# A change to a kernel

A Trainium2 kernel in Tile for eight cores. Each change is traced through the code before it is run; then its result is given, and at the end why.

## The inputs

From the reference program:

~~~python
kernel_name = 'mk_xattn_ffn_d1_seqx_r4_3e3110'
~~~

The reference program's inputs, by name, type and shape, before any split over the cores:

~~~text
x: bfloat16 [1, 2048, 256]
ctx_1024: bfloat16 [1, 1601, 256]
L0_xattn_Wq: bfloat16 [256, 256]
L0_xattn_bq: bfloat16 [256]
L0_xattn_Wk: bfloat16 [256, 256]
L0_xattn_bk: bfloat16 [256]
L0_xattn_Wv: bfloat16 [256, 256]
L0_xattn_bv: bfloat16 [256]
L0_xattn_Wo: bfloat16 [256, 256]
L0_xattn_bo: bfloat16 [256]
L0_ffn_W_in: bfloat16 [256, 1024]
L0_ffn_b_in: bfloat16 [1024]
L0_ffn_W_out: bfloat16 [1024, 256]
L0_ffn_b_out: bfloat16 [256]
~~~

## The kernel

This version passes the check below.

~~~python
import numpy as np
import ml_dtypes
from concourse import bass, bass_isa, library_config, mybir
from concourse.libnrt import PhysicalAddress
from concourse.replica_groups import get_dma_mask_from_physical, logical_to_physical_core_id
F32 = mybir.dt.float32
F32R = mybir.dt.float32r
BF = mybir.dt.bfloat16
ALU = mybir.AluOpType
ACT = mybir.ActivationFunctionType
AX = mybir.AxisListType
I16 = mybir.dt.int16
L=2048
def slot_freqs(s):
    if s:
        return [(s+128*k,kind,2.0) for k in range(16) for kind in (0,1)]
    o=[(128*k,0,1.0 if k in(0,8) else 2.0) for k in range(9)]+[(128*k,1,2.0) for k in range(1,8)]
    return o+[(64+128*k,kind,2.0) for k in range(8) for kind in (0,1)]
def make_tables():
    t1=np.arange(128); t2=np.arange(16)
    F1=np.zeros((128,128)); F1inv=np.zeros((128,128))
    for s in range(64):
        if s==0:
            F1[:,0]=1; F1[:,1]=(-1.0)**t1
            F1inv[0]=1; F1inv[1]=(-1.0)**t1
        else:
            F1[:,2*s]=np.cos(2*np.pi*s*t1/128); F1[:,2*s+1]=-np.sin(2*np.pi*s*t1/128)
            F1inv[2*s]=np.cos(2*np.pi*s*t1/128); F1inv[2*s+1]=-np.sin(2*np.pi*s*t1/128)
    G=np.zeros((8,128,2,2,128))
    TA=np.zeros((8,128,2,2,16))
    CT=np.zeros((8,128,2,2,128))
    AB=np.zeros((8,128,2,2,2,16))
    G1=np.zeros((8,128,2,2,8,8)); G2=np.zeros((8,128,2,2,8,8))
    tau1=np.arange(16); tau2=np.arange(128)
    for r in range(8):
        for g in range(2):
            for sl in range(4):
                s=8*r+4*g+sl
                for i,(f,kind,c) in enumerate(slot_freqs(s)):
                    p=32*sl+i
                    w=2*np.pi*f/L
                    for R in range(8):
                        for tp in range(2):
                            th=w*(2*R+tp)
                            k0=16*R+8*g+2*sl
                            if s==0:
                                comp=0 if f%128==0 else 1
                                G[r,k0+comp,g,tp,p]=np.cos(th) if kind==0 else -np.sin(th)
                            elif kind==0:
                                G[r,k0,g,tp,p]=np.cos(th); G[r,k0+1,g,tp,p]=np.sin(th)
                            else:
                                G[r,k0,g,tp,p]=-np.sin(th); G[r,k0+1,g,tp,p]=np.cos(th)
                    CT[r,p,g,0]=np.cos(w*tau2); CT[r,p,g,1]=np.sin(w*tau2)
                    C=np.cos(128*w*tau1); S=np.sin(128*w*tau1)
                    cc=c/L/256
                    if kind==0:
                        TA[r,p,g,0]=cc*C; TA[r,p,g,1]=-cc*S
                    else:
                        sg=1.0 if f<1024 else -1.0
                        TA[r,p,g,0]=sg*cc*S; TA[r,p,g,1]=sg*cc*C
                    AB[r,p,g,0,0]=C; AB[r,p,g,0,1]=-S
                    AB[r,p,g,1,0]=S; AB[r,p,g,1,1]=C
                    for R in range(8):
                        for lp in range(2):
                            th=w*(2*R+lp); ct,st=np.cos(th)*c/L,np.sin(th)*c/L
                            re1,re2=(ct,-st) if kind==0 else (-st,-ct)
                            im1,im2=(st,ct) if kind==0 else (ct,-st)
                            if s==0:
                                comp=0 if f%128==0 else 1
                                G1[r,p,g,lp,R,2*sl+comp]=re1; G2[r,p,g,lp,R,2*sl+comp]=re2
                            else:
                                G1[r,p,g,lp,R,2*sl]=re1; G2[r,p,g,lp,R,2*sl]=re2
                                G1[r,p,g,lp,R,2*sl+1]=im1; G2[r,p,g,lp,R,2*sl+1]=im2
    return F1,F1inv,G,TA,CT,AB,G1,G2
def r11(a):
    u = np.ascontiguousarray(np.asarray(a, np.float32)).view(np.uint32)
    u = (u + np.uint32(0x7FF) + ((u >> np.uint32(12)) & np.uint32(1))) & np.uint32(0xFFFFF000)
    return u.view(np.float32)
def input_shard_spec():
    return {
        "L0_ffn_W_in": (None, ("core_a", "core_b", "hbm")),
        "L0_ffn_W_out": (("core_a", "core_b", "hbm"), None),
    }
def kernel(tc, ins, outs):
    nc = tc.nc
    F1, F1inv, G, TA, CT, ABT, G1, G2 = make_tables()
    bf = lambda a: np.ascontiguousarray(a, dtype=np.float32).astype(ml_dtypes.bfloat16)
    c_f1 = nc.inline_tensor(r11(F1), name="c_f1")
    sel = np.tile(np.eye(16, dtype=np.float32), (8, 1))
    c_id = nc.inline_tensor(np.concatenate([np.eye(128, dtype=np.float32), sel], 1), name="c_id")
    F1invp = F1inv.reshape(8, 2, 8, 128).transpose(1, 0, 2, 3).reshape(128, 128)
    c_f1inv = nc.inline_tensor(bf(F1invp), name="c_f1inv")
    rows = np.zeros((8, 3, 128), np.float32)
    rows[0, 0] = F1[100]
    rows[:, 1:] = F1[:100].sum(0)
    rows[0, 1] += F1[100]
    c_f1r = nc.inline_tensor(r11(rows[:, 0]), name="c_f1r")
    hi = bf(rows.reshape(8, 384))
    lo = bf(rows.reshape(8, 384) - hi.astype(np.float32))
    c_row = nc.inline_tensor(np.stack([hi, lo], 1), name="c_row")
    Gv = G.reshape(8, 8, 2, 8, 2, 2, 128)
    Gn = np.stack([Gv[:, :, g, :, g] for g in range(2)], 0)
    Gn = Gn.transpose(1, 4, 2, 3, 0, 5).reshape(8, 128, 256)
    c_g = nc.inline_tensor(r11(Gn), name="c_g")
    c_pf = nc.inline_tensor(
        np.concatenate(
            [r11(CT.reshape(8, 128, 512)), TA.reshape(8, 128, 64), ABT.reshape(8, 128, 128)], 2
        ).astype(np.float32),
        name="c_pf",
    )
    WC = CT.transpose(0, 4, 2, 3, 1).reshape(8, 128, 512)
    c_pb = nc.inline_tensor(
        bf(np.concatenate([WC, G1.reshape(8, 128, 256), G2.reshape(8, 128, 256)], 2)), name="c_pb"
    )
    x, ctx, out = ins["x"], ins["ctx_1024"], outs[0]
    w = lambda n: ins["L0_xattn_" + n]
    ff = lambda n: ins["L0_ffn_" + n]
    pid = nc.sync.partition_id()
    with (
        tc.sbuf_pool(name="sb", bufs=1) as sb,
        tc.psum_pool(name="psw", bufs=1) as psw,
    ):
        T = lambda shape, dt, name: sb.tile(shape, dt, name=name)
        xt = T([128, 2, 256], BF, "xt")
        ct = T([128, 2, 256], BF, "ct")
        f1 = T([128, 128], F32R, "f1")
        g_r = T([128, 2, 128], F32R, "g_r")
        pf = T([128, 704], F32R, "pf")
        pb = T([128, 1024], BF, "pb")
        cid = T([128, 144], F32, "cid")
        f1inv = T([128, 128], BF, "f1inv")
        wq = T([128, 2, 256], BF, "wq")
        wk = T([128, 2, 256], BF, "wk")
        wv = T([128, 2, 256], BF, "wv")
        wo = T([128, 2, 256], BF, "wo")
        wi = T([128, 2, 128], BF, "wi")
        wu = T([128, 256], BF, "wu")
        f1k = T([101, 128], F32R, "f1k")
        prow = T([2, 3, 128], BF, "prow")
        brow = T([2, 3, 256], BF, "brow")
        binr = T([8, 128], BF, "binr")
        bo_b = T([128, 256], BF, "bo_b")
        bout_b = T([128, 256], BF, "bout_b")
        dk = T([128, 2, 256], F32R, "dk")
        dq = T([128, 2, 256], F32R, "dq")
        dv = T([128, 2, 258], BF, "dv")
        dw = T([128, 8, 512], BF, "dw")
        dc = T([128, 128], F32, "dc")
        da = T([128, 2, 258], BF, "da")
        dm1 = T([128, 8], F32, "dm1")
        dm2 = T([128, 8], F32, "dm2")
        do = T([128, 8, 2, 256], BF, "do")
        ident, sel16 = cid[:, 0:128], cid[:, 128:144]
        ct_r = pf[:, 0:512].rearrange("p (g x t) -> p g x t", g=2, x=2)
        ta = pf[:, 512:576].bitcast(F32).rearrange("p (g f) -> p g f", g=2)
        abt = pf[:, 576:704].bitcast(F32).rearrange("p (g a f) -> p g a f", g=2, a=2)
        wc = pb[:, 0:512].rearrange("t (g x p) -> t g x p", g=2, x=2)
        g1 = pb[:, 512:768].rearrange("p (g f) -> p g f", g=2)
        g2 = pb[:, 768:1024].rearrange("p (g f) -> p g f", g=2)
        eps = T([128, 1], F32, "eps")
        scr = T([128, 8], F32, "scr")
        orow = T([1, 128], BF, "orow")
        ones_f = T([128, 128], F32, "ones_f")
        q15 = T([128, 8], F32, "q15")
        heat = T([128, 512], BF, "heat")
        nc.vector.memset(eps[:], 1e-5)
        nc.vector.memset(heat[:], 0.0)
        with tc.manual_schedule(), tc.collective(
            replica_groups=[list(range(8))],
            shared_outs=[dk[:], dq[:], dv[:], dw[:], dc[:], da[:], dm1[:], dm2[:], do[:]],
            sems=16,
        ) as cc:
            sems = iter(list(cc.sems))
            def send(dst, src, **kw):
                sem = next(sems)
                inc = cc.remote_dma_broadcast_einops(dst, src, remote_sem=sem, **kw)
                cc.wait_inc(sem, inc, acquire=[dst])
            E1 = dict(rearrange="R (S g p) c -> S (R p) g c", sizes={"g": 2, "p": 8})
            V, A, PE, PO = nc.vector, nc.scalar, nc.tensor, nc.gpsimd
            mm = PE.matmul
            def warm(n):
                for _ in range(n):
                    mm(p_heat[:], lhsT=heat[:, 0:128], rhs=heat[:], start=True, stop=True)
            dyn = lambda t: t[bass.ds(pid, 1), :, :].rearrange("o p f -> (o p) f")
            wld = lambda n: w(n).rearrange("(k p) c -> p k c", p=128)
            xv = x.rearrange("o (p s) c -> p (o s c)", s=16)
            cv = ctx[0, 0:1600, :].rearrange("(p s) c -> p (s c)", s=16)
            nc.sync.dma_start(out=xt[:].rearrange("p a c -> p (a c)"), in_=xv[:, bass.ds(pid * 512, 512)])
            nc.sync.dma_start(out=ct[0:100, :, :].rearrange("p a c -> p (a c)"), in_=cv[:, bass.ds(pid * 512, 512)])
            nc.sync.dma_start(out=f1k[100:101, :].bitcast(F32), in_=c_f1r[bass.ds(pid, 1), :])
            nc.sync.dma_start(
                out=prow[:].rearrange("o a f -> o (a f)"),
                in_=c_row[bass.ds(pid, 1), :, :].rearrange("o p f -> (o p) f"),
            )
            nc.sync.dma_start(out=g_r[:].rearrange("p g f -> p (g f)").bitcast(F32), in_=dyn(c_g))
            nc.sync.dma_start(out=wv[:], in_=wld("Wv"))
            nc.sync.dma_start(out=wo[:], in_=wld("Wo"))
            nc.sync.dma_start(out=wi[:], in_=ff("W_in").rearrange("(k p) c -> p k c", p=128))
            nc.sync.dma_start(out=wu[:], in_=ff("W_out")[:, :])
            nc.sync.dma_start(out=pf[:].bitcast(F32), in_=dyn(c_pf))
            nc.scalar.dma_start(out=f1[:].bitcast(F32), in_=c_f1[:, :])
            nc.scalar.dma_start(out=f1k[0:100, :].bitcast(F32), in_=c_f1[0:100, :])
            nc.scalar.dma_start(out=cid[:], in_=c_id[:, :])
            nc.scalar.dma_start(out=wk[:], in_=wld("Wk"))
            nc.scalar.dma_start(out=wq[:], in_=wld("Wq"))
            PO.dma_start(out=ct[100:101, 0, :], in_=ctx[0, 1600:1601, :])
            for i, n in ((1, "bk"), (0, "bq")):
                PO.dma_start(out=brow[:, i, :], in_=w(n)[:].partition_broadcast(2))
            PO.dma_start(out=brow[:, 2, :], in_=w("bv")[:].partition_broadcast(2))
            V.memset(orow[:], 0.0)
            V.memset(orow[:, 0:1], 128.0)
            V.memset(ones_f[:], 1.0)
            V.memset(q15[:], 1.0 / 32767.0)
            A.activation(scr[:, 0:1], eps[:], ACT.Sqrt)
            p_heat = psw.tile([128, 512], F32, name="p_heat")
            warm(10)
            st = T([128, 2, 6], F32, "st")
            mv = T([128, 2, 2], F32, "mv")
            sd = T([128, 2], F32, "sd")
            rs = T([128, 2], F32, "rs")
            h = [T([128, 256], F32R, f"h{t}") for t in range(2)]
            ctr = [T([101 - t, 256], F32R, f"ctr{t}") for t in range(2)]
            wkr = T([128, 2, 256], F32R, "wkr")
            wqr = T([128, 2, 256], F32R, "wqr")
            cfr = [T([128, 2, 128], F32R, f"cfr{t}") for t in range(2)]
            uk = [T([128, 256], F32R, f"uk{t}") for t in range(2)]
            hfr = [T([128, 2, 128], F32R, f"hfr{t}") for t in range(2)]
            uq = [T([128, 256], F32R, f"uq{t}") for t in range(2)]
            cfb = T([128, 2, 2, 128], BF, "cfb")
            gb = T([128, 2, 128], BF, "gb")
            idb = T([128, 128], BF, "idb")
            idr = T([128, 128], F32R, "idr")
            woc = T([128, 2, 258], BF, "woc")
            def root(tp):
                A.activation(sd[:, tp : tp + 1], mv[:, tp, 1:2], ACT.Sqrt, bias=eps[:], scale=1.0)
            def norm(tp):
                V.tensor_scalar(
                    out=h[tp][:], in0=xt[:, tp, :], scalar1=mv[:, tp, 0:1], scalar2=rs[:, tp : tp + 1],
                    op0=ALU.subtract, op1=ALU.mult,
                )
            PO.tensor_copy(wkr[:], wk[:])
            PO.tensor_copy(wqr[:], wq[:])
            PO.tensor_copy(idb[:], ident)
            PO.tensor_copy(gb[:], g_r[:].bitcast(F32))
            PO.tensor_copy(idr[:], ident)
            PO.memset(woc[:, :, 256:258], 0.0)
            V.bn_stats(st[:, 0, :], xt[:, 0, :])
            V.bn_aggr(mv[:, 0, :], st[:, 0, :])
            root(0)
            A.copy(ctr[0][:], ct[0:101, 0, :])
            V.bn_stats(st[:, 1, :], xt[:, 1, :])
            V.reciprocal(rs[:, 0:1], sd[:, 0:1])
            V.bn_aggr(mv[:, 1, :], st[:, 1, :])
            root(1)
            A.copy(ctr[1][:], ct[0:100, 1, :])
            norm(0)
            V.reciprocal(rs[:, 1:2], sd[:, 1:2])
            norm(1)
            with tc.psum_pool(name="ps1", bufs=1) as ps1:
                PP = lambda shape, name: ps1.tile(shape, F32, name=name)
                p_uk = [PP([128, 256], f"p_uk{t}") for t in range(2)]
                p_uq = [PP([128, 256], f"p_uq{t}") for t in range(2)]
                p_cf = [PP([128, 2, 128], f"p_cf{t}") for t in range(2)]
                p_hf0 = PP([128, 2, 128], "p_hf0")
                p_hf = [p_hf0, p_cf[0]]
                def dft_x(tp):
                    for dh in range(2):
                        mm(
                            p_hf[tp][:, dh, :], lhsT=h[tp][:, dh * 128 : dh * 128 + 128], rhs=f1[:],
                            start=True, stop=True,
                        )
                    V.tensor_copy(hfr[tp][:], p_hf[tp][:])
                def dft_c(tp):
                    for dh in range(2):
                        mm(
                            p_cf[tp][:, dh, :], lhsT=ctr[tp][:, dh * 128 : dh * 128 + 128],
                            rhs=(f1k[:], f1[0:100, :])[tp], start=True, stop=True,
                        )
                    A.copy(cfr[tp][:], p_cf[tp][:])
                def project(p, tp, src, wr, dst, cp):
                    for dh in range(2):
                        mm(p[tp][:], lhsT=src[tp][:, dh, :], rhs=wr[:, dh, :], start=False, stop=dh == 1)
                    cp(dst[tp][:], p[tp][:])
                def sendkq(d, u, tp):
                    send(d[64 * tp : 64 * tp + 64], u[tp][:], **E1)
                dft_c(0)
                dft_x(0)
                dft_c(1)
                for tp in range(2):
                    mm(p_uq[tp][:], lhsT=orow[:], rhs=brow[0:1, 0, :], start=True, stop=False)
                    mm(p_uk[tp][:], lhsT=prow[:, 1 + tp, :], rhs=brow[:, 1, :], start=True, stop=False)
                V.tensor_copy(cfb[:, :, 0, :], cfr[0][:].bitcast(F32))
                project(p_uk, 0, cfr, wkr, uk, A.copy)
                sendkq(dk, uk, 0)
                dft_x(1)
                project(p_uk, 1, cfr, wkr, uk, A.copy)
                sendkq(dk, uk, 1)
                warm(1)
                V.tensor_copy(cfb[:, :, 1, :], cfr[1][:].bitcast(F32))
                project(p_uq, 0, hfr, wqr, uq, V.tensor_copy)
                sendkq(dq, uq, 0)
                project(p_uq, 1, hfr, wqr, uq, A.copy)
                sendkq(dq, uq, 1)
                PO.memset(pb[:, 0:2], 0.0)
                nc.sync.dma_start(out=pb[:], in_=dyn(c_pb))
                nc.sync.dma_start(out=bo_b[:], in_=w("bo")[:].partition_broadcast(128))
                nc.sync.dma_start(out=bout_b[:], in_=ff("b_out")[:].partition_broadcast(128))
                nc.sync.dma_start(out=f1inv[:], in_=c_f1inv[:, :])
                nc.sync.dma_start(out=binr[:], in_=ff("b_in").rearrange("(j p) -> j p", p=128))
            with tc.psum_pool(name="ps", bufs=1) as ps:
                def P(shape, name, dt=F32, tag="A", bufs=5):
                    return ps.tile(shape, dt, name=name, tag=tag, bufs=bufs)
                wos = T([128, 2], F32, "wos")
                wom = T([128, 2], F32, "wom")
                vfb = T([128, 2, 256], BF, "vfb")
                wsrc = T([128, 256], BF, "wsrc")
                bcol = T([128, 8], F32, "bcol")
                wmine = T([128, 512], BF, "wmine")
                am = T([128, 2], F32, "am")
                sc = T([128, 2], F32, "sc")
                isc = T([128, 2], F32, "isc")
                wtmp = T([128, 2, 256], I16, "wtmp")
                wib = T([128, 256], BF, "wib")
                def scale_w(i, src):
                    V.tensor_reduce(out=am[:, i : i + 1], in_=src, axis=AX.X, op=ALU.max, apply_absolute_value=True)
                    V.tensor_scalar(
                        out=isc[:, i : i + 1], in0=am[:, i : i + 1], scalar1=1e-8, scalar2=1.0 / 127.0,
                        op0=ALU.max, op1=ALU.mult,
                    )
                    V.reciprocal(sc[:, i : i + 1], isc[:, i : i + 1])
                def quant_w(eng, i, src, dst):
                    eng.tensor_scalar(
                        out=wtmp[:, i, :], in0=src, scalar1=sc[:, i : i + 1], scalar2=None, op0=ALU.mult
                    )
                    eng.tensor_scalar(
                        out=dst, in0=wtmp[:, i, :], scalar1=isc[:, i : i + 1], scalar2=None, op0=ALU.mult
                    )
                scale_w(1, wu[:])
                V.reduce_sum(wos[:], wo[:], axis=AX.X)
                quant_w(PO, 1, wu[:], wmine[:, 256:512])
                zk = T([128, 2, 256], F32, "zk")
                pq = T([128, 2], F32, "pq")
                junk = T([128, 2, 256], F32, "junk")
                taq = T([128, 2, 32], F32R, "taq")
                p_vf = [P([128, 256], f"p_vf{ch}") for ch in range(2)]
                def values(ch):
                    for dh in range(2):
                        mm(
                            p_vf[ch][:], lhsT=wv[:, dh, ch * 128 : ch * 128 + 128],
                            rhs=cfb[:, dh].rearrange("p t f -> p (t f)"), start=dh == 0, stop=False,
                        )
                    mm(
                        p_vf[ch][:], lhsT=brow[:, 2, ch * 128 : ch * 128 + 128],
                        rhs=prow[:, 1:3, :].rearrange("p t f -> p (t f)"), start=False, stop=True,
                    )
                values(0)
                for g in range(2):
                    p = P([128, 256], f"p_zk{g}")
                    mm(p[:], lhsT=g_r[:, g, :], rhs=dk[:, g, :], start=True, stop=True)
                    A.copy(zk[:, g, :], p[:])
                values(1)
                A.copy(vfb[:, 0, :], p_vf[0][:])
                A.copy(vfb[:, 1, :], p_vf[1][:])
                p_zq = []
                for g in range(2):
                    p = P([128, 256], f"p_zq{g}")
                    mm(p[:], lhsT=g_r[:, g, :], rhs=dq[:, g, :], start=True, stop=True)
                    p_zq.append(p)
                p_wt = P([128, 256], "p_wt", dt=BF, tag="S", bufs=2)
                for k in range(2):
                    PE.transpose(p_wt[:, k * 128 : k * 128 + 128], wi[:, k, :], idb[:])
                A.copy(wsrc[:], p_wt[:])
                warm(3)
                p_c = P([16, 128], "p_c", tag="S", bufs=2)
                for g in range(2):
                    V.tensor_tensor_reduce(
                        out=junk[:, g, :], in0=p_zq[g][:], in1=zk[:, g, :], scale=1.0, scalar=0.0,
                        op0=ALU.mult, op1=ALU.add, accum_out=pq[:, g : g + 1],
                    )
                    if g == 0:
                        A.activation(taq[:, g, :], ta[:, g, :], ACT.Copy, scale=pq[:, g : g + 1])
                        A.activation(scr[:, 1:2], pq[:, 0:1], ACT.Exp, scale=0.0)
                    else:
                        V.tensor_scalar(
                            out=taq[:, g, :], in0=ta[:, g, :], scalar1=pq[:, g : g + 1], scalar2=None, op0=ALU.mult
                        )
                    for xx in range(2):
                        mm(
                            p_c[:], lhsT=taq[:, g, xx * 16 : xx * 16 + 16], rhs=ct_r[:, g, xx, :],
                            start=g == 0 and xx == 0, stop=g == 1 and xx == 1,
                        )
                V.tensor_scalar(out=wom[:], in0=wos[:], scalar1=1.0 / 256, scalar2=None, op0=ALU.mult)
                V.tensor_scalar(out=woc[:, :, 256], in0=wos[:], scalar1=1.0 / 256, scalar2=None, op0=ALU.mult)
                V.tensor_scalar(
                    out=woc[:, 0, 0:256], in0=wo[:, 0, :], scalar1=wom[:, 0:1], scalar2=None, op0=ALU.subtract
                )
                cpart = T([16, 128], F32, "cpart")
                V.tensor_copy(cpart[:], p_c[:])
                send(dc[:], cpart[:], repeat="R p c -> S (R p) c")
                V.tensor_scalar(
                    out=woc[:, 1, 0:256], in0=wo[:, 1, :], scalar1=wom[:, 1:2], scalar2=None, op0=ALU.subtract
                )
                uv = [T([128, 258], BF, f"uv{t}") for t in range(2)]
                for tp in range(2):
                    p_uv = P([128, 258], f"p_uv{tp}")
                    for ch in range(2):
                        mm(
                            p_uv[:], lhsT=vfb[:, ch, tp * 128 : tp * 128 + 128], rhs=woc[:, ch, :],
                            start=ch == 0, stop=ch == 1,
                        )
                    A.copy(uv[tp][:], p_uv[:])
                    send(dv[64 * tp : 64 * tp + 64], uv[tp][:], **E1)
                bom = T([128, 2], F32, "bom")
                boc = T([128, 258], F32R, "boc")
                xc = T([128, 2, 258], F32R, "xc")
                nm = T([128, 2], F32, "nm")
                A.activation(junk[:, 0, :], bo_b[:], ACT.Copy, scale=1.0 / 256, accum_out=bom[:, 0:1])
                A.mul(bom[:, 1:2], bom[:, 0:1], -1.0)
                A.activation(boc[:, 0:256], bo_b[:], ACT.Identity, bias=bom[:, 1:2], scale=1.0)
                A.copy(boc[:, 256:257], bom[:, 0:1])
                A.mul(nm[:], mv[:, :, 0], -1.0)
                A.copy(xc[:, :, 256:257], mv[:, :, 0:1])
                scale_w(0, wsrc[:])
                quant_w(V, 0, wsrc[:], wib[:])
                warm(2)
                p_s = P([16, 128], "p_s", tag="S", bufs=2)
                mm(p_s[:], lhsT=sel16, rhs=dc[:], start=True, stop=True)
                m16 = T([16, 16], F32, "m16")
                wrk = T([16, 128], F32, "wrk")
                corr = T([16, 128], F32, "corr")
                mblk = T([16, 2, 16, 8], F32, "mblk")
                diag = cid[0:16, 0:16].unsqueeze(2).to_broadcast([16, 16, 8])
                warm(2)
                p_cand = P([128, 2, 128], "p_cand")
                V.max(m16[:, 0:8], p_s[:])
                PO.tensor_tensor(
                    out=mblk[:, 0], in0=m16[:, 0:8].unsqueeze(1).to_broadcast([16, 16, 8]), in1=diag, op=ALU.mult
                )
                PO.memset(xc[:, :, 257:258].bitcast(F32), 0.0)
                PO.memset(boc[:, 257:258].bitcast(F32), 0.0)
                PO.load_library(library_config._reserved_4)
                V.match_replace(wrk[:], m16[:, 0:8], p_s[:], -3.0e38)
                V.max(m16[:, 8:16], wrk[:])
                V.tensor_tensor(
                    out=mblk[:, 1], in0=m16[:, 8:16].unsqueeze(1).to_broadcast([16, 16, 8]), in1=diag, op=ALU.mult
                )
                A.copy(corr[:], p_s[:])
                zv = T([128, 2, 258], BF, "zv")
                p_zv = [P([128, 258], f"p_zv{g}") for g in range(2)]
                for i in range(2):
                    mm(
                        p_cand[:, i, :], lhsT=ones_f[0:16, :], rhs=mblk[:, i].rearrange("k a b -> k (a b)"),
                        start=True, stop=True,
                    )
                p_wb = P([128, 256], "p_wb", dt=BF)
                for k in range(2):
                    PE.transpose(p_wb[:, k * 128 : k * 128 + 128], wib[:, k * 128 : k * 128 + 128], idb[:])
                p_ct = P([128, 16], "p_ct", tag="S", bufs=2)
                PE.transpose(p_ct[:], corr[:], ident[0:16, 0:16])
                warm(1)
                for g in range(2):
                    mm(p_zv[g][:], lhsT=gb[:, g, :], rhs=dv[:, g, :], start=True, stop=True)
                A.copy(wmine[:, 0:256], p_wb[:])
                cands = p_cand[:].rearrange("p i c -> p (i c)")
                top = T([128, 16], F32, "top")
                wr2 = T([128, 256], F32, "wr2")
                V.max(top[:, 0:8], cands)
                nmax = T([128, 1], F32, "nmax")
                A.mul(nmax[:], top[:, 0:1], -1.0)
                ex = T([128, 16], F32, "ex")
                A.activation(ex[:], p_ct[:], ACT.Exp, bias=nmax[:], scale=1.0)
                for g in range(2):
                    A.copy(zv[:, g, :], p_zv[g][:])
                for lp in range(2):
                    A.activation(xc[:, lp, 0:256], xt[:, lp, :], ACT.Identity, bias=nm[:, lp : lp + 1], scale=1.0)
                V.match_replace(wr2[:], top[:, 0:8], cands, -3.0e38)
                V.max(top[:, 8:16], wr2[:])
                wts = T([128, 16], BF, "wts")
                zrow = T([128, 1], F32, "zrow")
                V.scalar_tensor_tensor(
                    out=wts[:], in0=p_ct[:], scalar=top[:, 14:15], in1=ex[:], op0=ALU.is_ge, op1=ALU.mult,
                    accum_out=zrow[:],
                )
                warm(3)
                p_gw = P([128, 2, 32], "p_gw", tag="S", bufs=2)
                for g in range(2):
                    for xx in range(2):
                        mm(p_gw[:, g, xx * 16 : xx * 16 + 16], lhsT=wc[:, g, xx, :], rhs=wts[:], start=True, stop=True)
                p_z = P([128, 1], "p_z", tag="S", bufs=2)
                mm(p_z[:], lhsT=ones_f[:], rhs=zrow[:], start=True, stop=True)
                prod = T([128, 4, 32], F32, "prod")
                ab = T([128, 2, 2], F32, "ab")
                ltmp = T([128, 2, 128], BF, "ltmp")
                lz = T([128, 2, 128], BF, "lz")
                ag = T([128, 2, 258], BF, "ag")
                rz = T([128, 1], F32, "rz")
                def spec(g, a):
                    V.tensor_tensor_reduce(
                        out=prod[:, 2 * a + g, :], in0=p_gw[:, g, :], in1=abt[:, g, a, :], scale=1.0, scalar=0.0,
                        op0=ALU.mult, op1=ALU.add, accum_out=ab[:, g, a : a + 1],
                    )
                def lmat(g):
                    V.scalar_tensor_tensor(
                        out=lz[:, g, :], in0=g2[:, g, :], scalar=ab[:, g, 1:2], in1=ltmp[:, g, :],
                        op0=ALU.mult, op1=ALU.add,
                    )
                spec(0, 0)
                spec(1, 0)
                A.activation(ltmp[:, 1, :], g1[:, 1, :], ACT.Copy, scale=ab[:, 1, 0:1])
                spec(0, 1)
                V.tensor_scalar(out=ltmp[:, 0, :], in0=g1[:, 0, :], scalar1=ab[:, 0, 0:1], scalar2=None, op0=ALU.mult)
                spec(1, 1)
                lmat(0)
                lmat(1)
                for g in range(2):
                    p_ag = P([128, 258], f"p_ag{g}")
                    mm(p_ag[:], lhsT=lz[:, g, :], rhs=zv[:, g, :], start=True, stop=True)
                    if g == 1:
                        V.tensor_copy(ag[:, g, :], p_ag[:])
                    else:
                        A.copy(ag[:, g, :], p_ag[:])
                    send(
                        da[64 * g : 64 * g + 64], ag[:, g, :], rearrange="R (l S p) c -> S (R p) l c",
                        sizes={"l": 2, "p": 8},
                    )
                send(dw[:], wmine[:], repeat="R p c -> S p R c")
                p_x2 = [P([128, 258], f"p_x2{lp}") for lp in range(2)]
                for lp in range(2):
                    mm(p_x2[lp][:], lhsT=idr[:], rhs=xc[:, lp, :], start=True, stop=False)
                for lp in range(2):
                    mm(p_x2[lp][:], lhsT=idr[:], rhs=boc[:], start=False, stop=False)
                p_bi = P([128, 8], "p_bi", dt=BF, tag="S", bufs=2)
                PE.transpose(p_bi[:], binr[:], idb[0:8, 0:8])
                A.copy(bcol[:], p_bi[:])
                A.activation(scr[:, 2:3], ag[:, 0, 0:1], ACT.Sqrt, scale=0.0)
                warm(3)
                f1z = T([128, 128], BF, "f1z")
                V.reciprocal(rz[:], p_z[:])
                V.tensor_scalar(out=f1z[:], in0=f1inv[:], scalar1=rz[:], scalar2=None, op0=ALU.mult)
                ss = T([128, 2], F32, "ss")
                amx = T([128, 2], F32, "amx")
                for lp in range(2):
                    mm(p_x2[lp][:], lhsT=f1z[:], rhs=da[:, lp, :], start=False, stop=True)
                def square(lp):
                    A.activation(junk[:, lp, :], p_x2[lp][:, 0:256], ACT.Square, accum_out=ss[:, lp : lp + 1])
                def absmax(lp):
                    V.tensor_reduce(
                        out=amx[:, lp : lp + 1], in_=p_x2[lp][:, 0:256], axis=AX.X, op=ALU.max,
                        apply_absolute_value=True,
                    )
                square(0)
                absmax(1)
                square(1)
                absmax(0)
                warm(4)
                sd2 = T([128, 2], F32, "sd2")
                r2 = T([128, 2], F32, "r2")
                A.activation(sd2[:], ss[:], ACT.Sqrt, bias=eps[:], scale=1.0 / 256)
                A.activation(scr[:, 3:4], sd2[:, 0:1], ACT.Gelu, scale=0.0)
                V.reciprocal(r2[:], sd2[:])
                am1 = T([128, 1], F32, "am1")
                V.tensor_tensor_reduce(
                    out=scr[:, 4:6], in0=amx[:], in1=r2[:], scale=1.0 / 32767, scalar=1e-8 / 32767, op0=ALU.mult, op1=ALU.max,
                    accum_out=am1[:],
                )
                def amax_send(am, dm, name):
                    every = T([128, 1], F32, name + "e")
                    PO.partition_all_reduce(every[:], am[:], channels=128, reduce_op=bass_isa.ReduceOp.max)
                    send(dm[:], every[:], repeat="R p c -> S p (R c)")
                def amax_get(dm, name):
                    s = T([128, 1], F32, name + "s")
                    inv = T([128, 1], F32, name + "inv")
                    V.reduce_max(inv[:], dm[:], axis=AX.X)
                    V.reciprocal(s[:], inv[:])
                    return s, inv
                h2 = T([128, 2, 256], F32, "h2")
                def scale_h2(lp):
                    V.tensor_scalar(
                        out=h2[:, lp, :], in0=p_x2[lp][:, 0:256], scalar1=r2[:, lp : lp + 1], scalar2=None, op0=ALU.mult
                    )
                amax_send(am1, dm1, "m1")
                scale_h2(0)
                scale_h2(1)
                p_ht = [P([128, 256], f"p_ht{ch}") for ch in range(2)]
                for lp in range(2):
                    for ch in range(2):
                        PE.transpose(p_ht[ch][:, lp * 128 : lp * 128 + 128], h2[:, lp, ch * 128 : ch * 128 + 128], ident)
                s1, inv1 = amax_get(dm1, "m1")
                warm(3)
                htmp = T([128, 2, 256], I16, "htmp")
                hq = T([128, 2, 256], BF, "hq")
                V.tensor_scalar(out=htmp[:, 0, :], in0=p_ht[0][:], scalar1=s1[:], scalar2=None, op0=ALU.mult)
                A.activation(htmp[:, 1, :], p_ht[1][:], ACT.Copy, scale=s1[:])
                for ch in range(2):
                    V.tensor_scalar(out=hq[:, ch, :], in0=htmp[:, ch, :], scalar1=inv1[:], scalar2=None, op0=ALU.mult)
                hid = T([128, 8, 256], BF, "hid")
                am2 = T([128, 8], F32, "am2")
                for jt in range(8):
                    p_h = P([128, 256], f"p_h{jt}")
                    for ch in range(2):
                        mm(
                            p_h[:], lhsT=dw[:, jt, ch * 128 : ch * 128 + 128], rhs=hq[:, ch, :],
                            start=ch == 0, stop=ch == 1,
                        )
                    A.activation(hid[:, jt, :], p_h[:], ACT.Gelu, bias=bcol[:, jt : jt + 1], scale=1.0)
                    V.tensor_reduce(
                        out=am2[:, jt : jt + 1], in_=hid[:, jt, :], axis=AX.X, op=ALU.max,
                        apply_absolute_value=True,
                    )
                warm(4)
                am2m = T([128, 1], F32, "am2m")
                V.tensor_tensor_reduce(
                    out=junk[:, 0, 0:8], in0=am2[:], in1=q15[:], scale=1.0, scalar=1e-8 / 32767, op0=ALU.mult,
                    op1=ALU.max, accum_out=am2m[:],
                )
                amax_send(am2m, dm2, "m2")
                xb2 = T([128, 2, 256], F32, "xb2")
                x2m = T([128, 2], F32, "x2m")
                for lp in range(2):
                    V.tensor_copy(x2m[:, lp : lp + 1], p_x2[lp][:, 256:257])
                    V.scalar_tensor_tensor(
                        out=xb2[:, lp, :], in0=p_x2[lp][:, 0:256], scalar=x2m[:, lp : lp + 1], in1=bout_b[:],
                        op0=ALU.add, op1=ALU.add,
                    )
                warm(3)
                s2, inv2 = amax_get(dm2, "m2")
                warm(2)
                hdq = T([128, 8, 2, 128], BF, "hdq")
                hdt = T([128, 8, 2, 128], I16, "hdt")
                hidv = hid[:].rearrange("p j (l t) -> p j l t", l=2)
                p_o = [P([128, 256], f"p_o{lp}") for lp in range(2)]
                def round_v(lp, a, b):
                    V.tensor_scalar(
                        out=hdt[:, a:b, lp, :], in0=hidv[:, a:b, lp, :], scalar1=s2[:], scalar2=None, op0=ALU.mult
                    )
                def cast_v(lp, a, b):
                    V.tensor_copy(hdq[:, a:b, lp, :], hdt[:, a:b, lp, :])
                def ffn2(lp):
                    for n, jt in enumerate(range(8)):
                        mm(p_o[lp][:], lhsT=hdq[:, jt, lp, :], rhs=dw[:, jt, 256:512], start=n == 0, stop=n == 7)
                def finish(lp):
                    V.scalar_tensor_tensor(
                        out=do[:, 0, lp, :], in0=p_o[lp][:], scalar=inv2[:], in1=xb2[:, lp, :],
                        op0=ALU.mult, op1=ALU.add,
                    )
                round_v(0, 0, 1)
                round_v(0, 1, 4)
                cast_v(0, 0, 1)
                cast_v(0, 1, 4)
                round_v(0, 4, 8)
                cast_v(0, 4, 8)
                A.activation(hdt[:, 4:8, 1, :], hidv[:, 4:8, 1, :], ACT.Copy, scale=s2[:])
                A.copy(hdq[:, 4:8, 1, :], hdt[:, 4:8, 1, :])
                round_v(1, 0, 4)
                cast_v(1, 0, 4)
                for lp in range(2):
                    ffn2(lp)
                for lp in range(2):
                    finish(lp)
                ov = out.rearrange("o (p r l) c -> (o p) r l c", r=8, l=2)
                arrived = [[next(sems) for lp in range(2)] for far in range(2)]
                for arm in tc.SwitchCoreId([mybir.EngineType.Pool, mybir.EngineType.SP], n=128):
                    node = arm.node_id_4
                    me = arm.logical % 8
                    phys = lambda r: logical_to_physical_core_id(arm.logical - me + r, node)
                    masks = [get_dma_mask_from_physical(phys(r), phys(0)) for r in range(1, 8)]
                    peer = PhysicalAddress.from_phys(phys(0), node_id=node)
                    if me:
                        for lp in range(2):
                            cc.remote_dma(
                                do[:, me, lp, :], do[:, 0, lp, :], remote_sem=arrived[me // 4][lp], pid=peer.pnc,
                                routing_id=peer.rid, dma_engine_mask=masks[me - 1],
                            )
                    else:
                        for lp in range(2):
                            nc.sync.dma_start(out=ov[:, 0, lp, :], in_=do[:, 0, lp, :])
                        for lp in range(2):
                            for far in range(2):
                                lo, hi = max(4 * far, 1), 4 * far + 4
                                total = sum(bin(masks[r - 1]).count("1") for r in range(lo, hi))
                                cc.wait_inc(arrived[far][lp], total, acquire=[do[:, lo:hi, lp, :]])
                        for far, lp in ((0, 0), (1, 0), (0, 1), (1, 1)):
                            rs_ = slice(max(4 * far, 1), 4 * far + 4)
                            nc.sync.dma_start(out=ov[:, rs_, lp, :], in_=do[:, rs_, lp, :])
~~~

## The check

Each version is built for the chip and then run in the instruction-level simulator with its race detector on. The run must end, and the outputs must be finite and agree with the reference within bounds. A version can fail by a data race, a semaphore race, a deadlock, NaN or inf, wrong values, a read of memory that it has not written, or a refusal by the build. The simulator fills memory that was never written with NaN and refuses most reads of bytes that still belong to an earlier tile. Tile gives a tile its slot at its first write; tiles of one tag take their slots in the order in which the code first writes them, while other ready work may be reordered; a deadlock over slots is found when the kernel is built. The race detector takes semaphore waits and drains, with what follows from them, as order. Queue order serves between TensorE's matmuls and transposes, except in the row-tile case below; on another engine it does not order a compute instruction's write after an earlier compute instruction's read, whatever the distance. It also counts as data races, when nothing orders them, two engines on one PSUM bank and 32-partition quadrant, reads included; two matmuls from different row tiles of one tiling mode into one bank and quadrant; and two Pool instructions in which different Q7 cores both read or both write the same 16 partitions, the cores being counted from each operand's start partition. A wait on an engine's compute instruction covers its earlier compute instructions. Most reads of SBUF or PSUM bytes last written under another tensor's name are refused, padding included.

## Change 1, to the kernel above

~~~diff
--- before.py
+++ after.py
@@ -411,15 +411,14 @@
                     A.copy(uv[tp][:], p_uv[:])
                     send(dv[64 * tp : 64 * tp + 64], uv[tp][:], **E1)
                 bom = T([128, 2], F32, "bom")
-                boc = T([128, 258], F32R, "boc")
+                boc = T([128, 256], F32, "boc")
                 xc = T([128, 2, 258], F32R, "xc")
                 nm = T([128, 2], F32, "nm")
                 A.activation(junk[:, 0, :], bo_b[:], ACT.Copy, scale=1.0 / 256, accum_out=bom[:, 0:1])
                 A.mul(bom[:, 1:2], bom[:, 0:1], -1.0)
-                A.activation(boc[:, 0:256], bo_b[:], ACT.Identity, bias=bom[:, 1:2], scale=1.0)
-                A.copy(boc[:, 256:257], bom[:, 0:1])
+                A.activation(boc[:], bo_b[:], ACT.Identity, bias=bom[:, 1:2], scale=1.0)
                 A.mul(nm[:], mv[:, :, 0], -1.0)
-                A.copy(xc[:, :, 256:257], mv[:, :, 0:1])
+                A.activation(xc[:, :, 256:257], mv[:, :, 0:1], ACT.Identity, bias=bom[:, 0:1], scale=1.0)
                 scale_w(0, wsrc[:])
                 quant_w(V, 0, wsrc[:], wib[:])
                 warm(2)
@@ -431,13 +430,13 @@
                 mblk = T([16, 2, 16, 8], F32, "mblk")
                 diag = cid[0:16, 0:16].unsqueeze(2).to_broadcast([16, 16, 8])
                 warm(2)
-                p_cand = P([128, 2, 128], "p_cand")
+                p_ca = P([128, 128], "p_ca")
+                p_cb = P([128, 128], "p_cb")
                 V.max(m16[:, 0:8], p_s[:])
                 PO.tensor_tensor(
                     out=mblk[:, 0], in0=m16[:, 0:8].unsqueeze(1).to_broadcast([16, 16, 8]), in1=diag, op=ALU.mult
                 )
                 PO.memset(xc[:, :, 257:258].bitcast(F32), 0.0)
-                PO.memset(boc[:, 257:258].bitcast(F32), 0.0)
                 PO.load_library(library_config._reserved_4)
                 V.match_replace(wrk[:], m16[:, 0:8], p_s[:], -3.0e38)
                 V.max(m16[:, 8:16], wrk[:])
@@ -447,33 +446,35 @@
                 A.copy(corr[:], p_s[:])
                 zv = T([128, 2, 258], BF, "zv")
                 p_zv = [P([128, 258], f"p_zv{g}") for g in range(2)]
-                for i in range(2):
-                    mm(
-                        p_cand[:, i, :], lhsT=ones_f[0:16, :], rhs=mblk[:, i].rearrange("k a b -> k (a b)"),
-                        start=True, stop=True,
-                    )
+                mm(p_ca[:], lhsT=ones_f[0:16, :], rhs=mblk[:, 0].rearrange("k a b -> k (a b)"), start=True, stop=True)
+                p_ct = P([128, 16], "p_ct", tag="S", bufs=2)
+                PE.transpose(p_ct[:], corr[:], ident[0:16, 0:16])
+                mm(p_cb[:], lhsT=ones_f[0:16, :], rhs=mblk[:, 1].rearrange("k a b -> k (a b)"), start=True, stop=True)
+                top = T([128, 16], F32, "top")
+                wr2 = T([128, 256], F32, "wr2")
+                nmax = T([128, 1], F32, "nmax")
+                ex = T([128, 16], F32, "ex")
+                V.max(top[:, 0:8], p_ca[:])
+                V.match_replace(wr2[:, 0:128], top[:, 0:8], p_ca[:], -3.0e38)
+                def residual(lp):
+                    V.scalar_tensor_tensor(
+                        out=xc[:, lp, 0:256], in0=xt[:, lp, :], scalar=nm[:, lp : lp + 1], in1=boc[:],
+                        op0=ALU.add, op1=ALU.add,
+                    )
+                A.copy(wr2[:, 128:256], p_cb[:])
+                A.mul(nmax[:], top[:, 0:1], -1.0)
+                A.activation(ex[:], p_ct[:], ACT.Exp, bias=nmax[:], scale=1.0)
                 p_wb = P([128, 256], "p_wb", dt=BF)
+                for g in range(2):
+                    mm(p_zv[g][:], lhsT=gb[:, g, :], rhs=dv[:, g, :], start=True, stop=True)
                 for k in range(2):
                     PE.transpose(p_wb[:, k * 128 : k * 128 + 128], wib[:, k * 128 : k * 128 + 128], idb[:])
-                p_ct = P([128, 16], "p_ct", tag="S", bufs=2)
-                PE.transpose(p_ct[:], corr[:], ident[0:16, 0:16])
-                warm(1)
-                for g in range(2):
-                    mm(p_zv[g][:], lhsT=gb[:, g, :], rhs=dv[:, g, :], start=True, stop=True)
-                A.copy(wmine[:, 0:256], p_wb[:])
-                cands = p_cand[:].rearrange("p i c -> p (i c)")
-                top = T([128, 16], F32, "top")
-                wr2 = T([128, 256], F32, "wr2")
-                V.max(top[:, 0:8], cands)
-                nmax = T([128, 1], F32, "nmax")
-                A.mul(nmax[:], top[:, 0:1], -1.0)
-                ex = T([128, 16], F32, "ex")
-                A.activation(ex[:], p_ct[:], ACT.Exp, bias=nmax[:], scale=1.0)
+                p_bi = P([128, 8], "p_bi", dt=BF, tag="S", bufs=2)
+                PE.transpose(p_bi[:], binr[:], idb[0:8, 0:8])
                 for g in range(2):
                     A.copy(zv[:, g, :], p_zv[g][:])
-                for lp in range(2):
-                    A.activation(xc[:, lp, 0:256], xt[:, lp, :], ACT.Identity, bias=nm[:, lp : lp + 1], scale=1.0)
-                V.match_replace(wr2[:], top[:, 0:8], cands, -3.0e38)
+                A.copy(bcol[:], p_bi[:])
+                A.copy(wmine[:, 0:256], p_wb[:])
                 V.max(top[:, 8:16], wr2[:])
                 wts = T([128, 16], BF, "wts")
                 zrow = T([128, 1], F32, "zrow")
@@ -481,13 +482,15 @@
                     out=wts[:], in0=p_ct[:], scalar=top[:, 14:15], in1=ex[:], op0=ALU.is_ge, op1=ALU.mult,
                     accum_out=zrow[:],
                 )
-                warm(3)
+                residual(0)
+                warm(2)
                 p_gw = P([128, 2, 32], "p_gw", tag="S", bufs=2)
                 for g in range(2):
                     for xx in range(2):
                         mm(p_gw[:, g, xx * 16 : xx * 16 + 16], lhsT=wc[:, g, xx, :], rhs=wts[:], start=True, stop=True)
                 p_z = P([128, 1], "p_z", tag="S", bufs=2)
                 mm(p_z[:], lhsT=ones_f[:], rhs=zrow[:], start=True, stop=True)
+                warm(2)
                 prod = T([128, 4, 32], F32, "prod")
                 ab = T([128, 2, 2], F32, "ab")
                 ltmp = T([128, 2, 128], BF, "ltmp")
@@ -524,35 +527,28 @@
                         sizes={"l": 2, "p": 8},
                     )
                 send(dw[:], wmine[:], repeat="R p c -> S p R c")
+                A.activation(scr[:, 2:3], ag[:, 0, 0:1], ACT.Sqrt, scale=0.0)
+                residual(1)
+                V.reciprocal(rz[:], p_z[:])
                 p_x2 = [P([128, 258], f"p_x2{lp}") for lp in range(2)]
+                p_x2b = [P([128, 256], f"p_x2b{lp}", tag="S", bufs=2) for lp in range(2)]
                 for lp in range(2):
                     mm(p_x2[lp][:], lhsT=idr[:], rhs=xc[:, lp, :], start=True, stop=False)
-                for lp in range(2):
-                    mm(p_x2[lp][:], lhsT=idr[:], rhs=boc[:], start=False, stop=False)
-                p_bi = P([128, 8], "p_bi", dt=BF, tag="S", bufs=2)
-                PE.transpose(p_bi[:], binr[:], idb[0:8, 0:8])
-                A.copy(bcol[:], p_bi[:])
-                A.activation(scr[:, 2:3], ag[:, 0, 0:1], ACT.Sqrt, scale=0.0)
-                warm(3)
+                    mm(p_x2b[lp][:], lhsT=idr[:], rhs=xc[:, lp, 0:256], start=True, stop=False)
+                warm(2)
                 f1z = T([128, 128], BF, "f1z")
-                V.reciprocal(rz[:], p_z[:])
                 V.tensor_scalar(out=f1z[:], in0=f1inv[:], scalar1=rz[:], scalar2=None, op0=ALU.mult)
                 ss = T([128, 2], F32, "ss")
                 amx = T([128, 2], F32, "amx")
                 for lp in range(2):
                     mm(p_x2[lp][:], lhsT=f1z[:], rhs=da[:, lp, :], start=False, stop=True)
-                def square(lp):
+                    mm(p_x2b[lp][:], lhsT=f1z[:], rhs=da[:, lp, 0:256], start=False, stop=True)
+                for lp in range(2):
                     A.activation(junk[:, lp, :], p_x2[lp][:, 0:256], ACT.Square, accum_out=ss[:, lp : lp + 1])
-                def absmax(lp):
                     V.tensor_reduce(
-                        out=amx[:, lp : lp + 1], in_=p_x2[lp][:, 0:256], axis=AX.X, op=ALU.max,
-                        apply_absolute_value=True,
-                    )
-                square(0)
-                absmax(1)
-                square(1)
-                absmax(0)
-                warm(4)
+                        out=amx[:, lp : lp + 1], in_=p_x2b[lp][:], axis=AX.X, op=ALU.max, apply_absolute_value=True
+                    )
+                warm(6)
                 sd2 = T([128, 2], F32, "sd2")
                 r2 = T([128, 2], F32, "r2")
                 A.activation(sd2[:], ss[:], ACT.Sqrt, bias=eps[:], scale=1.0 / 256)
~~~

### Trace

1. The diff in order.
 - `boc` becomes [128, 256] F32 and loses columns 256 and 257. `xc[:, :, 256:257]` is now an Identity of the mean with bias `bom[:, 0:1]`.
 - `p_cand` splits into `p_ca` and `p_cb`, both tag "A". The memset of `boc` column 257 goes.
 - The candidate matmuls, `p_ct`, `top`, `wr2`, `nmax` and `ex` are reordered. `match_replace` now covers only `wr2[:, 0:128]`, and ScalarE fills 128:256. `p_zv` is written before `p_wb`.
 - `p_bi` and `bcol` move up. `residual(lp)` on VectorE replaces the ScalarE write of `xc[:, lp, 0:256]`. Some `warm` counts change.
 - The Sqrt preload and `V.reciprocal(rz[:], p_z[:])` move before the `p_x2` matmuls.
 - Two tiles `p_x2b` on tag "S" are added. The `boc` matmuls go, and `absmax` reads `p_x2b`.

2. Arithmetic of the residual. Before, columns 0:256 were (x − mean) + `boc`, summed by two identity matmuls. Now `residual` computes `xt + nm + boc` with `nm` = −mean and `boc` = bo − mean(bo), and one matmul adds it. Column 256 was `mv` + `bom` through two matmuls; it is now `mv` + `bom[:, 0:1]` through the activation's bias. Column 257 of `xc` is still zeroed by `PO.memset(xc[:, :, 257:258].bitcast(F32), 0.0)`. Every column of the 258-wide `rhs=xc[:, lp, :]` therefore has a writer. No remaining line reads `boc` beyond 256.

3. Is `residual` legal? `in0=xt` is bf16 and `in1=boc` is fp32, both in SBUF from partition 0, so both inputs share a quadrant. `nm[:, lp:lp+1]` is a [P,1] fp32 scalar. The output is F32R, written as such by the engine, as `norm` writes `h`. The Trainium skill says that VectorE computes in fp32 and converts stream inputs, so mixed dtypes are no obstacle. The new activation has shape [128,2,1] on both sides with a [128,1] bias. Legal.

4. Does taking the first eight from `p_ca` alone lose any candidates? `mblk[:, 0]` holds, for each of 16 rows, its own top eight: 16×8 = 128 values. An element among the global top eight has at most seven above it, so it is within its row's top eight and sits in `p_ca`. `V.max(top[:, 0:8], p_ca[:])` is therefore the global top eight. `match_replace` strikes exactly those from `p_ca`. The ninth to sixteenth lie in the struck `p_ca` or in `p_cb`, which together form `wr2` (128 + 128 = 256). `top[:, 14:15]` is still the fifteenth. With ties, the old replace scanned the `p_ca` half first as well. The values are preserved.

5. Who writes `wr2` before `V.max(top[:, 8:16], wr2[:])`? VectorE writes 0:128 earlier on its own queue, and `A.copy(wr2[:, 128:256], p_cb[:])` writes the rest. Both are plain tile accesses under that name, so Tile's tracked dependencies supply the waits. `top[:, 8:16]` is disjoint from the `top[:, 0:8]` that `match_replace` reads, and from the `top[:, 0:1]` that `nmax` reads. No unordered overlap.

6. Tag "S", two slots, by order of first write: `p_wt` slot 0, `p_c` slot 1, `p_s` 0, `p_ct` 1, `p_bi` 0, `p_gw` 1, `p_z` 0, `p_x2b0` 1, `p_x2b1` 0.
 - `p_ct` needs the `p_c` reader, `V.tensor_copy(cpart[:], p_c[:])`, which is earlier.
 - `p_bi` needs the `p_s` readers: `V.max`, `match_replace` and the `corr` copy, all earlier.
 - `p_gw` needs `ex` and `wts` done; it consumes `wts` anyway.
 - `p_z` needs `A.copy(bcol[:], p_bi[:])`, which stands before it on ScalarE behind the `zv` copies; those wait on `p_zv`, written before `p_bi` on TensorE.
 - `p_x2b0` needs the four `spec` reads of `p_gw`.
 - `p_x2b1` needs the reader of `p_z`.

 Could that last one be a cycle? Only if the reciprocal sat after something waiting on the `p_x2b` matmuls. It was moved: `V.reciprocal(rz[:], p_z[:])` now precedes them and waits only on `p_z` and on VectorE's earlier work. Closed.

7. Tag "A", five slots. The order is `p_ca`, `p_cb`, `p_zv0`, `p_zv1`, `p_wb`: five live tiles at worst, after `p_uv0` and `p_uv1`, whose readers are the `uv` copies. `p_ag0` and `p_ag1` follow once `p_ca` (VectorE) and `p_cb` (ScalarE) are read. `p_x2[0]` and `p_x2[1]` need the `zv` copies or the `wmine` copy, all earlier than the `ag` copies. While the two `p_x2` tiles stay live, three slots serve `p_ht` and `p_h`, the same number as before. Banks: 1 heat + 5 + 2 = 8, unchanged.

8. Queue cycle among the engines in the reordered part, operations in order.
 - TensorE: `p_ca` (waits Pool's `mblk[:, 0]`), `p_ct` (waits ScalarE's `corr`), `p_cb` (waits VectorE's `mblk[:, 1]`), `p_zv`, `p_wb`, `p_bi`.
 - VectorE: `mblk[:, 1]`, max of `p_ca`, `match_replace`, max of `wr2`, `wts`, `residual(0)`.
 - ScalarE: `corr`, copy of `p_cb`, `nmax`, `ex`, `zv`, `bcol`, `wmine`.

 VectorE emits `mblk[:, 1]` before it waits on `p_ca`; `p_ca` needs only Pool, which needs `m16[:, 0:8]`. ScalarE's copy of `p_cb` waits on `mblk[:, 1]`, already ahead. No loop. Pool's `load_library` keeps its place.

9. Across cores: sends keep the order `dc`, `dv` twice, `da` twice, `dw`, so `next(sems)` hands out the same semaphores. `p_zv` now waits for `dv` before `p_wb`, but every core sends `dv` before that point without needing `p_wb`. `wmine[:, 0:256]` is written before `send(dw[:], ...)`. No gap.

10. PSUM sharing in the new square and absmax. ScalarE reads `p_x2[lp]`, and VectorE reads `p_x2b[lp]` in another bank, so the pair no longer touches one bank. `scale_h2` reads `p_x2` later through `r2`, which follows `ss`. `p_x2b` begins with `start=True`, accumulates `f1z` × `da[:, lp, 0:256]` and ends with `stop=True`, alone in its bank; the Trainium skill's warning about two open groups in one bank × quadrant does not bite. Its operands match those of `p_x2` column by column, so `amx` sees the same values.

11. Reads of moved data: `binr` is loaded in the earlier DMA group, before the moved transpose. `idb` comes from Pool at the start. The Sqrt preload reads `ag[:, 0, 0:1]`, written by `A.copy` for g == 0. `residual(1)` precedes the matmul on `xc[:, 1, :]`, and no earlier line reads that part. Removing the `boc` memset removes one Pool write and leaves no dependent wait.

12. Space: `boc` shrinks by 8 bytes per partition and `p_x2b` stays inside its two existing banks.

13. Weighing: no fault survives. The riskiest new access is `p_x2b1` taking the slot of `p_z`, closed by the moved `V.reciprocal(rz[:], p_z[:])`. Next is the half-width `match_replace`, closed by the argument in step 4. Rounding changes slightly because the residual is rounded to F32R once instead of in two parts, which is no worse. The forecast is that the version passes.

Verdict before the run: it passes the check (chance of passing: 88 in 100).

### Result

The version passed the check.

## Why change 1 passed

A near version read memory that it had not written, or went out of bounds:

~~~text
concourse.bass_interp.WorkerFailure: Worker process crashed during simulation: 1 (exit code 1), 2 (exit code 1), 3 (exit code 1), 4 (exit code 1), 5 (exit code 1), 6 (exit code 1), 7 (exit code 1), 8 (exit code 1)
Worker 1 raised RuntimeError: Attempt to read data for sbuf tensor wmine_284 (id: 69) accessed memory that's partially uninitialized
(The other workers' errors are in this exception's `raised`, and on stderr.)
~~~

From that version to this one:

~~~diff
--- before.py
+++ after.py
@@ -475,4 +475,5 @@
                     A.copy(zv[:, g, :], p_zv[g][:])
                 A.copy(bcol[:], p_bi[:])
+                A.copy(wmine[:, 0:256], p_wb[:])
                 V.max(top[:, 8:16], wr2[:])
                 wts = T([128, 16], BF, "wts")
@@ -527,5 +528,4 @@
                     )
                 send(dw[:], wmine[:], repeat="R p c -> S p R c")
-                A.copy(wmine[:, 0:256], p_wb[:])
                 A.activation(scr[:, 2:3], ag[:, 0, 0:1], ACT.Sqrt, scale=0.0)
                 residual(1)
~~~

The easiest place to break was `wmine`, whose two halves have different writers. `quant_w(PO, 1, wu[:], wmine[:, 256:512])` fills the upper half early; only `A.copy(wmine[:, 0:256], p_wb[:])` fills the lower. This change moves that copy, and `send(dw[:], wmine[:], repeat="R p c -> S p R c")` reads all 512 columns.

In the passing version the copy stands after `A.copy(bcol[:], p_bi[:])`, far ahead of the send. The near version placed it one line after the send. Dependencies follow the order in which the code writes accesses, so there the copy is a later write that must wait for the read, and the read finds columns 0:256 unwritten. The message fits: it names `wmine_284` as "partially uninitialized", which is the state with one half filled. The unchanged kernel had its copy right after the `p_zv` matmuls, also before the send. The deciding rule is the code's write-before-read order, confirmed by the message.

The other risks close in the code. `wr2` gets columns 0:128 from `match_replace` and 128:256 from `A.copy(wr2[:, 128:256], p_cb[:])` before `V.max(top[:, 8:16], wr2[:])`. `p_x2b1` takes the slot of `p_z`, whose reader `V.reciprocal(rz[:], p_z[:])` now comes first.

On a chip. No chip run of this version is shown, and a pass in the simulator leaves that open.

The trace in hindsight. The forecast was right. Step 9 holds the line that the near version shows to matter: "`wmine[:, 0:256]` is written before `send(dw[:], ...)`". Step 13 ranked the slot of `p_z` as riskier; steps 6 to 8 closed the slot and queue doubts, and the clean run settles those for the simulator.

Recounted: nine tiles in tag "S" with `p_x2b1` on slot 0; 1 + 5 + 2 = 8 banks; 128 + 128 = 256 candidates; 8 bytes saved in `boc`. One remark in step 4, that the old replace scanned the `p_ca` half first on ties, rested on a guess, but the remaining multiset is the same either way.

To carry over. When a copy that fills one part of a send buffer is moved, check that it still stands before the send in program order, and that every column the send reads has a writer ahead of it.
